# A change to a kernel

A Trainium2 kernel in raw Bass. Each change is traced through the code before it is run; then its result is given, and at the end why.

## The inputs

The reference program's inputs, by name, type and shape:

~~~text
L0_attn_a_x: float32 [8, 256, 128]
L0_attn_a_Wr: float32 [128, 128]
L0_attn_a_Wk: float32 [128, 128]
L0_attn_a_Wv: float32 [128, 128]
L0_attn_a_Wo: float32 [128, 128]
L0_attn_a_decay: float32 [128]
L0_attn_a_ln_w: float32 [128]
L0_attn_b_rotation_params: float32 [16, 8]
L0_attn_b_entangle_params: float32 [16, 8]
L0_ffn_gate_w: float32 [128, 8]
L0_ffn_gate_b: float32 [8]
L0_ffn_w1: float32 [8, 128, 256]
L0_ffn_b1: float32 [8, 256]
L0_ffn_w2: float32 [8, 256, 128]
L0_ffn_b2: float32 [8, 128]
L1_attn_a_time_decay: float32 [16, 1]
L1_attn_a_time_first: float32 [16, 1]
L1_attn_a_time_mix: float32 [1, 1, 128]
L1_attn_a_Wk: float32 [128, 128]
L1_attn_a_Wv: float32 [128, 128]
L1_attn_a_Wr: float32 [128, 128]
L1_attn_a_Wo: float32 [128, 128]
L1_attn_b_A_log: float32 [128, 16]
L1_attn_b_W_xdt: float32 [64, 128]
L1_attn_b_b_xdt: float32 [64]
L1_attn_b_W_dt: float32 [128, 64]
L1_attn_b_b_dt: float32 [128]
L1_attn_b_W_B: float32 [16, 128]
L1_attn_b_b_B: float32 [16]
L1_attn_b_W_C: float32 [16, 128]
L1_attn_b_b_C: float32 [16]
L1_attn_b_D: float32 [128]
L1_ffn_gamma: float32 [128]
L1_ffn_beta: float32 [128]
L1_ffn_w_q: float32 [2048, 128]
L1_ffn_keys: float32 [8, 32, 2, 128]
L1_ffn_key_in: float32 [1024, 128]
L1_ffn_key_out: float32 [1024, 128]
~~~

## The kernel

This version passes the check below. Parts that the changes do not touch are left out, as marked.

~~~python
import concourse.bass as bass
from concourse import mybir
from contextlib import ExitStack
F32 = mybir.dt.float32
F32R = mybir.dt.float32r
BF16 = mybir.dt.bfloat16
F16 = mybir.dt.float16
U32 = mybir.dt.uint32
ALU = mybir.AluOpType
ACT = mybir.ActivationFunctionType
AX = mybir.AxisListType
B, T, D = 8, 256, 128
N = B * T
NT = N // 128
CW = 512
NC = N // CW
BPC = CW // T
HEADS, HD = 16, 8
E, HID, TOPE = 8, 256, 2
HT = HID // 128
NS, DTR = 16, 64
PH, NK = 8, 32
TOPK = 8
NE = NK * NK
ET = NE // 128
LN_EPS, RMS_EPS, BN_EPS = 1e-5, 1e-6, 1e-5
W_STEP, W_ROWS = 32, 96
# ... lines 28 to 31 left out
def along(a, n):
    return a.unsqueeze(len(a.shape)).broadcast_to([*a.shape, n])
def across(a, n):
    return a.unsqueeze(len(a.shape) - 1).broadcast_to([*a.shape[:-1], n, a.shape[-1]])
class Norm:
# ... lines 37 to 83 left out
    def dve_chunk(self, e, c):
        k = self.k
        e.wait_ge(self.rstd_ready, c + 1)
        e.tensor_tensor(k.zT[:, chunk(c)], k.bank[c][:, :], k.rstd[:, c % 2, :],
# ... lines 88 to 92 left out
def high_part(e, dst, src):
    return e.tensor_scalar(dst.bitcast(U32), src.bitcast(U32), CUT, CUT, ALU.logical_shift_right, ALU.logical_shift_left)
def product(e, out, w, x, start=True, stop=True):
    pairs = ((0, 0), (0, 1), (1, 0))
    for i, (a, b) in enumerate(pairs):
        mm = e.matmul(out, w[a], x[b], start=start and i == 0, stop=stop and i == len(pairs) - 1)
    return mm
# ... lines 100 to 109 left out
    def sb(name, shape, dt=F32):
        return made(nc.sbuf_tensor(f"{name}_{k.stage}", shape, dt))
    def sem(name):
        sems.append(nc.alloc_semaphore(name=f"{name}_{k.stage}"))
        return sems[-1]
    return ctx, sb, sem
def load_the_rest(e, t, k, raw):
# ... lines 117 to 119 left out
        e.dma_start(raw.w[:, j, :], t[name]).then_inc(raw.w_loaded, 16)
    e.dma_start(raw.key_in[:, :, :], t["L1_ffn_key_in"].rearrange("(s p) d -> p s d", p=128)).then_inc(raw.keys_loaded, 16)
    kr = t["L1_ffn_keys"].rearrange("(g h) n p c -> g (h n) p c", g=2)
# ... lines 123 to 129 stand in the diff
    def row(v, lo, n):
        return raw.small[v:v + 1, 0, lo:lo + n]
    for v, name in ((V_BDT, "L1_attn_b_b_dt"), (V_D, "L1_attn_b_D"), (V_GAMMA, "L1_ffn_gamma"), (V_BETA, "L1_ffn_beta")):
        e.dma_start(row(v, 0, D), t[name].rearrange("(a n) -> a n", a=1)).then_inc(raw.small_loaded, 16)
    for v, name in ((V_ROT, "L0_attn_b_rotation_params"), (V_ENT, "L0_attn_b_entangle_params")):
        e.dma_start(row(v, 0, D), t[name].rearrange("(o h) d -> o (h d)", o=1)).then_inc(raw.small_loaded, 16)
    e.dma_start(row(V_MIX, 0, D), t["L1_attn_a_time_mix"].rearrange("a b n -> (a b) n")).then_inc(raw.small_loaded, 16)
# ... lines 137 to 146 left out
    for s in range(0, W_ROWS, W_STEP):
        e.dma_start(k.b2[s:s + E, :], t["L0_ffn_b2"]).then_inc(raw.rest_loaded, 16)
class Raw:
    def __init__(self, sb, sem):
# ... lines 151 to 153 left out
        self.key_in = sb("key_in_nat", [128, ET, D])
        self.keys = sb("keys_nat", [128, 2, 2, 128])
        self.wq = sb("wq_nat", [128, 2 * PH, D])
        self.small = sb("small_nat", [128, 4, 128])
        self.w1, self.w1cut = sb("w1", [128, E, HID]), sb("w1cut", [128, E, HID])
        self.w2, self.w2cut = sb("w2", [128, E * HT, D]), sb("w2cut", [128, E * HT, D])
        self.by_head = sb("by_head", [128, HEADS])
        self.w_loaded, self.keys_loaded, self.small_loaded = sem("w_loaded"), sem("keys_loaded"), sem("small_loaded")
        self.experts_loaded, self.rest_loaded = sem("experts_loaded"), sem("rest_loaded")
def copy_groups(e, engine, k, groups, which, packed, done):
    for g in which:
# ... lines 165 to 169 left out
        if engine == "scalar":
            e.activation(dst, src, ACT.Copy).then_inc(done, 1)
        else:
            e.tensor_copy(dst, src).then_inc(done, 1)
def setup(nc, k, t, raw):
    ctx, sb, sem = phase(nc, k)
    with ctx:
# ... lines 177 to 181 left out
        with nc.Block() as block:
# ... lines 183 to 195 left out
            def _(e):
                e.memset(k.ident[:, :], 0.0).then_inc(filled, 1)
                e.memset(k.mean[:, :], 1.0 / D).then_inc(filled, 1)
# ... lines 199 to 211 left out
                e.tensor_copy(k.iota_f[:, :], k.iota_i[:, :]).then_inc(const, 1)
                e.wait_ge(const, 4)
            @block.tensor
            def _(e):
                e.wait_ge(const, 1)
                for c in range(NC):
                    e.wait_ge(load_x[c], 16)
                    for j in range(4):
                        mm = e.transpose(k.bank[c][:, j * 128:(j + 1) * 128], xin[:, 4 * c + j, :], k.ident[:, :])
                    mm.then_inc(packed, 1)
# ... lines 222 to 224 left out
def prepare(nc, k, raw):
    ctx, sb, sem = phase(nc, k)
    with ctx:
# ... lines 228 to 234 left out
        groups = [keysT[:, :, :], k.w1T[:, :, :], k.key_inT[:, chunk(0)], k.key_inT[:, chunk(1)], k.smallT[:, :, :]]
        with nc.Block() as block:
            @block.gpsimd
            def _(e):
                e.wait_ge(raw.small_loaded, 16 * 17)
                for r in (32, 64):
                    e.tensor_copy(raw.small[r:r + 1, 3, :].rearrange("o (h d) -> o h d", h=HEADS),
                                  along(raw.by_head[r:r + 1, :], HD)).then_inc(spread, 1)
            @block.tensor
            def _(e):
                e.wait_ge(raw.keys_loaded, 16 * 4)
                e.wait_ge(raw.w_loaded, 16 * 4)
                for g in range(len(groups)):
# ... lines 248 to 250 left out
                    for j in range(4):
                        mm = e.transpose(k.bank[g][:, j * 128:(j + 1) * 128], sources[g][j], k.ident[:, :])
                    mm.then_inc(packed, 1)
                e.wait_ge(copied, 1)
                for p in range(2):
                    for h in range(PH):
                        s = p * PH + h
                        mm = e.matmul(k.bank[7][:, s * NK:(s + 1) * NK], raw.wq[:, s, :],
                                      keysT[:, p, h * NK:(h + 1) * NK], start=True, stop=True)
                mm.then_inc(multiplied, 1)
            @block.scalar
            def _(e):
                copy_groups(e, "scalar", k, groups, range(1, len(groups), 2), packed, copied_act)
                e.wait_ge(multiplied, 1)
                e.activation(k.M[:, :], k.bank[7][:, :], ACT.Copy).then_inc(copied_act, 1)
            @block.vector
            def _(e):
                copy_groups(e, "vector", k, groups, range(0, len(groups), 2), packed, copied)
                e.wait_ge(copied, 3)
                e.tensor_scalar(k.qscale[:, :], k.vec(V_ROT), k.vec(V_ENT), float(1.0 / HD ** 0.5),
                                ALU.mult, ALU.mult).then_inc(fold, 1)
# ... lines 272 to 278 stand in the diff
        xout = sb("xout", [128, NT, D])
        turned, copied, stored = sem("turned"), sem("copied"), sem("stored")
        outr = out.rearrange("b (s p) d -> p (b s) d", p=128)
        with nc.Block() as block:
            @block.tensor
            def _(e):
                for c in range(NC):
                    for j in range(4):
                        mm = e.transpose(k.bank[c][:, j * 128:(j + 1) * 128],
                                         k.xT[:, (4 * c + j) * 128:(4 * c + j + 1) * 128], k.ident[:, :])
                    mm.then_inc(turned, 1)
# ... lines 290 to 301 left out
def decay_attention(nc, k, t, raw):
    ctx, sb, sem = phase(nc, k)
    with ctx:
# ... lines 305 to 317 left out
        lg_ready, rs_ready, yn_ready, o_ready, x_done = sem("lg_ready"), sem("rs_ready"), sem("yn_ready"), sem("o_ready"), sem("x_done")
# ... lines 319 to 435 left out
def mixture(nc, k):
    ctx, sb, sem = phase(nc, k)
    with ctx:
# ... lines 439 to 456 left out
        expert_done, x_done = sem("expert_done"), sem("x_done")
# ... lines 458 to 462 left out
        def wait(e, s, v):
            if not (isinstance(v, int) and v <= 0):
                e.wait_ge(s, v)
# ... lines 466 to 470 left out
        with nc.Block() as block:
            @block.gpsimd
            def _(e):
# ... lines 474 to 485 left out
                def body(c):
                    for x in range(E):
                        for s in range(HT):
                            wait(e, high_ready, c * JT + x * HT + s + 1)
                            wait(e, expert_done, c * E + (x - 3))
                            e.tensor_tensor(hl[:, x % 4, s, :], h[:, x % 4, s, :], hcut[:, x % 4, s, :],
                                            ALU.subtract).then_inc(low_ready, 1)
                every_chunk(e, body)
            @block.tensor
            def _(e):
# ... lines 496 to 515 left out
                def second(c, x):
# ... lines 517 to 519 left out
                    for s in range(HT):
                        wait(e, hh_ready, c * JT + x * HT + s + 1)
                        wait(e, low_ready, c * JT + x * HT + s + 1)
                        mm = product(e, k.bank[SUM][:, :], [a[:, x, s, :] for a in (k.w2h, k.w2l)],
# ... lines 524 to 527 left out
                for t in range(NT):
                    mm = e.transpose(k.bank[W0][:, t * E:(t + 1) * E], gate[:, t * 128:(t + 1) * 128], k.ident[0:E, 0:E])
# ... lines 530 to 533 left out
                for c in range(NC):
                    for q in range(4):
                        mm = e.transpose(k.bank[W0 + c][0:W_ROWS, q * 128:(q + 1) * 128], part[:, 4 * c + q, :], k.ident[:, :])
# ... lines 537 to 542 left out
                def body(c):
                    end = isinstance(c, int) and c == NC - 1
                    for x in range(E):
                        if not (end and x + AHEAD >= E):
                            first(c + (x + AHEAD) // E, (x + AHEAD) % E)
                        if not (end and x + 2 >= E):
                            spread(c + (x + 2) // E, (x + 2) % E)
                        second(c, x)
                every_chunk(e, body)
            @block.scalar
            def _(e):
# ... lines 554 to 578 left out
                def body(c):
                    end = isinstance(c, int) and c == NC - 1
                    for x in range(E):
                        round_high(c, x)
                        if not (end and x + AHEAD >= E):
                            relu(c + (x + AHEAD) // E, (x + AHEAD) % E)
                every_chunk(e, body)
            @block.vector
            def _(e):
# ... lines 588 to 616 left out
                number = k.iota_f[:, 0:E].unsqueeze(1).broadcast_to([128, NT, E])
# ... lines 618 to 638 left out
                def add(c):
# ... lines 640 to 642 left out
                def body(c):
                    for x in range(E):
                        wait(e, w_mm, c * E + x + 1)
                        for s in range(HT):
                            wait(e, h_ready, c * JT + x * HT + s + 1)
                            e.tensor_tensor(h[:, x % 4, s, :], k.bank[W0 + x % 2][:, :], h[:, x % 4, s, :],
                                            ALU.mult).then_inc(hw_ready, 1)
                        for s in range(HT):
                            wait(e, hh_ready, (c * E + x - 3) * HT)
                            wait(e, low_ready, (c * E + x - 3) * HT)
                            wait(e, hw_ready, c * JT + x * HT + s + 1)
                            high_part(e, hcut[:, x % 4, s, :], h[:, x % 4, s, :]).then_inc(high_ready, 1)
                        if x == 0 and not (isinstance(c, int) and c == 0):
                            add(c - 1)
# ... lines 657 to 660 left out
QK_ROWS = 6 * HD
HC = HD + 1
COLS, CB = 4, 32
MAX_ROWS = 3
HALF = HEADS // 2
# ... lines 666 to 671 left out
def head_attention(nc, k):
    ctx, sb, sem = phase(nc, k)
    with ctx:
# ... lines 675 to 686 left out
        both = sb("both", [128, 2, T])
# ... lines 688 to 696 left out
        recip_ready, o_ready, o_turned, x_done = sem("recip_ready"), sem("o_ready"), sem("o_turned"), sem("x_done")
# ... lines 698 to 701 left out
        def wait(e, s, v):
            if not (isinstance(v, int) and v <= 0):
                e.wait_ge(s, v)
        with nc.Block() as block:
# ... lines 706 to 807 left out
            def _(e):
                ln.pe(e)
                for c in range(NC):
# ... lines 811 to 813 left out
                    for j in range(4):
                        mm = e.transpose(k.bank[4 + c % 2][:, j * 128:(j + 1) * 128],
# ... lines 816 to 818 left out
                def scores_for_max(b, n):
# ... lines 820 to 823 left out
                    for x in range(2):
                        mm = e.matmul(k.bank[a][:, x * T:(x + 1) * T],
# ... lines 826 to 828 left out
                def turn_max(b):
                    wait(e, max_ready, (b + 1) * G1)
                    wait(e, x_done, b - 1)
                    for s in range(2):
                        mm = e.transpose(k.bank[7][0:HEADS, s * 128:(s + 1) * 128], m[:, s, :], k.ident[:, :])
                    mm.then_inc(mt_ready, 1)
                def scores(b, g):
# ... lines 836 to 839 left out
                    for j in range(2):
                        for a in range(2):
                            rows = slice(64 * a, 64 * a + QK_ROWS + MAX_ROWS)
                            mm = e.matmul(k.psum[:, 2 + 2 * (g % 2) + a, j * T:(j + 1) * T],
# ... lines 844 to 846 left out
                def values(b, u, g):
# ... lines 848 to 851 left out
                    for j in range(2):
                        for a in range(2):
                            h = head(g, a)
                            c = h // 2
                            mm = e.matmul(k.bank[6][c * CB:(c + 1) * CB, a * T:(a + 1) * T], Vh[:, u, j, HALF * a + h, :],
                                          P[:, g % 2, a, j, :], start=(g % 4 == 0 and j == 0), stop=(g % 4 == 3 and j == 1))
                    mm.then_inc(pv_group, 1)
                def turn_both(b):
# ... lines 860 to 862 left out
                    for i in range(2):
                        for r in range(2):
                            mm = e.transpose(k.bank[7][:, (2 * i + r) * 128:(2 * i + r + 1) * 128],
                                             both[:, r, i * 128:(i + 1) * 128], k.ident[:, :])
                    mm.then_inc(both_turned, 1)
                def turn_out(b):
                    wait(e, o_ready, b + 1)
                    for i in range(2):
                        mm = e.transpose(k.bank[7][:, i * 128:(i + 1) * 128], o[:, i, :], k.ident[:, :])
# ... lines 872 to 900 left out
            def _(e):
# ... lines 902 to 952 left out
                def add(b):
# ... lines 954 to 968 left out
def time_mix_attention(nc, k):
    ctx, sb, sem = phase(nc, k)
    with ctx:
# ... lines 972 to 982 left out
        w1_ready, w_ready, prep, step, kv_ready, y_ready, o_ready, x_done = sem("w1_ready"), sem("w_ready"), sem("prep"), sem("step"), sem("kv_ready"), sem("y_ready"), sem("o_ready"), sem("x_done")
# ... lines 984 to 988 left out
        with nc.Block() as block:
# ... lines 990 to 1023 left out
            def _(e):
# ... lines 1025 to 1035 left out
                def weights(c):
                    e.wait_ge(kc_ready, c + 1)
                    if c >= 2:
                        e.wait_ge(step, (c - 2) * DVE_STEPS + DVE_STEPS)
                        e.wait_ge(en_ready, c - 1)
                        e.wait_ge(den_ready, 2 * (c - 1))
                    e.activation(ek[:, c % 2, :], kc[:, c % 2, :], ACT.Exp).then_inc(ek_ready, 1)
                    e.wait_ge(ek_ready, c + 1)
                    e.activation(en[:, c % 2, :], ek[:, c % 2, :], ACT.Identity, scale=now[:, 0:1],
                                 bias=floor[:, 0:1]).then_inc(en_ready, 1)
# ... lines 1046 to 1062 left out
            def _(e):
# ... lines 1064 to 1082 left out
                def add(c):
# ... lines 1084 to 1115 left out
def state_space(nc, k):
    ctx, sb, sem = phase(nc, k)
    with ctx:
# ... lines 1119 to 1134 left out
        h_ready, hc_ready, y_mm, zd_ready, x_done, a_now_ready = sem("h_ready"), sem("hc_ready"), sem("y_mm"), sem("zd_ready"), sem("x_done"), sem("a_now_ready")
        pick_ready, mid_moved, restart = sem("pick_ready"), sem("mid_moved"), sem("restart")
        def wait(e, s, v):
            if not (isinstance(v, int) and v <= 0):
                e.wait_ge(s, v)
# ... lines 1140 to 1149 left out
        with nc.Block() as block:
# ... lines 1151 to 1222 left out
            def _(e):
# ... lines 1224 to 1256 left out
                def state(n, s):
                    wait(e, a_now_ready, n + 1)
                    for c in range(NC):
# ... lines 1260 to 1262 left out
                        e.activation(Bs[:, c, :], k.bank[c % 2][:, :], ACT.Copy).then_inc(bs_ready, 1)
# ... lines 1264 to 1268 left out
            def _(e):
                e.wait_ge(picked, 4)
                e.tensor_copy(pick[:, :, :], along(one_of[:, :], 128)).then_inc(pick_ready, 1)
# ... lines 1272 to 1274 left out
                def steps_in(c):
# ... lines 1276 to 1281 left out
                    e.tensor_scalar(v[:, u, :], k.bank[2 + u][:, :], k.vec(V_BDT), None, ALU.add).then_inc(v_ready, 1)
# ... lines 1283 to 1285 left out
                def steps_out(c):
# ... lines 1287 to 1290 left out
                    e.scalar_tensor_tensor(out=dt[:, chunk(c)], in0=v[:, u, :], scalar=0.0, in1=neg[:, u, :],
                                           op0=ALU.max, op1=ALU.add).then_inc(dt_ready, 1)
                    e.wait_ge(dt_ready, c + 1)
                    e.tensor_tensor(dtu[:, chunk(c)], dt[:, chunk(c)], k.zT[:, chunk(c)], ALU.mult).then_inc(dtu_ready, 1)
# ... lines 1295 to 1299 left out
                def column(n, s):
                    wait(e, ab_ready, (n - 1) * NC)
                    e.tensor_copy(a_now[:, s:s + 1], k.A[:, bass.ds(n, 1)]).then_inc(a_now_ready, 1)
                def state(n, s):
                    if not (isinstance(n, int) and n == NS - 1):
                        column(n + 1, 1 - s)
                    for c in range(NC):
# ... lines 1307 to 1310 left out
                        e.tensor_tensor_scan(h[:, c, :], Ab[:, c, :], Bu[:, c, :], 0.0, ALU.mult, ALU.add).then_inc(h_ready, 1)
# ... lines 1312 to 1318 left out
                for c in range(NC):
                    e.scalar_tensor_tensor(out=k.zT[:, chunk(c)], in0=k.zT[:, chunk(c)], scalar=k.vec(V_D),
                                           in1=k.xT[:, chunk(c)], op0=ALU.mult, op1=ALU.add).then_inc(zd_ready, 1)
                for c in range(NC):
                    e.wait_ge(zd_ready, c + 1)
                    e.wait_ge(y_mm, (NS - 1) * NC + c + 1)
                    e.tensor_tensor(k.xT[:, chunk(c)], k.bank[4 + c][:, :], k.zT[:, chunk(c)], ALU.add).then_inc(x_done, 1)
PAIRS = NT // 2
PW = 256
PK = PH * TOPK
FOLDS = 4
OW = 64
QW = 32
# ... lines 1332 to 1345 stand in the diff
        cand, cand_key = sb("cand", [128, 2 * PH, CAND]), sb("cand_key", [128, CAND, 2 * PH], F16)
        best, pos, posf = sb("best", [128, 2 * PH, 8]), sb("pos", [128, 2 * PH, 8], U32), sb("posf", [128, TOPK, 2 * PH], F16)
        hit = sb("hit", [128, CAND, TOPK, 2 * PH], F16)
        expert_i = sb("expert_i", [128, 2 * PK], U32)
        split_i, split = sb("split_i", [128, 2, 2 * PK], U32), sb("split", [128, 2, 2 * PK])
        shifted, ex = sb("shifted", [128, 2 * PH, 8]), sb("ex", [128, 2 * PH, 8])
        total, share = sb("total", [128, 2 * PH]), sb("share", [128, 2 * PH, 8])
# ... lines 1353 to 1364 stand in the diff
        expert_i_ready, split_i_ready, split_ready = sem("expert_i_ready"), sem("split_i_ready"), sem("split_ready")
        shifted_ready, ex_ready, total_ready, share_ready = sem("shifted_ready"), sem("ex_ready"), sem("total_ready"), sem("share_ready")
        turned, turned_out, turned_out_part, low_share, at_ready = sem("turned"), sem("turned_out"), sem("turned_out_part"), sem("low_share"), sem("at_ready")
        rows_ready, oh_ready, outer_mm, wg_ready, out_mm, x_done, settled, folded = sem("rows_ready"), sem("oh_ready"), sem("outer_mm"), sem("wg_ready"), sem("out_mm"), sem("x_done"), sem("settled"), sem("folded")
        high_out, joined = sem("high_out"), sem("joined")
        def wait(e, s, v):
            if not (isinstance(v, int) and v <= 0):
                e.wait_ge(s, v)
        def last(p, n=1):
            return isinstance(p, int) and p + n >= PAIRS
# ... lines 1375 to 1378 left out
        def loop(e, body):
            body(0)
            with e.Fori(1, PAIRS - 2) as p:
                body(p)
            body(PAIRS - 2)
            body(PAIRS - 1)
        with nc.Block() as block:
            @block.tensor
            def _(e):
                ln.pe(e)
                def sim(p):
                    wait(e, xn_ready, p + 1)
                    for t in range(2):
                        n = sim_use(p) + t
                        wait(e, a_used, n - 1)
                        e.matmul(k.bank[A0 + t][:, :], xn[:, t * 128:(t + 1) * 128], k.M[:, :],
                                 start=True, stop=True).then_inc(a_mm, 1)
# ... lines 1396 to 1405 stand in the diff
                    wait(e, share_ready, p + 1)
                    wait(e, turned_out, p)
                    wait(e, low_share, p)
                    for i, src in enumerate((split[:, 0, :], split[:, 1, :], share[:, :, :].rearrange("p a b -> p (a b)"))):
                        mm = e.transpose(k.bank[TB][:, i * 128:(i + 1) * 128], src, k.ident[:, :])
# ... lines 1411 to 1431 stand in the diff
                sim(1)
                turn(0)
                def body(p):
                    if not last(p, 2):
                        sim(p + 2)
                    activations(p)
                    outer(p, 0)
                    outer(p, 1)
# ... lines 1440 to 1450 stand in the diff
                e.activation(bn_scale[:, :], bn_log[:, :], ACT.Exp, scale=-0.5).then_inc(bn_rstd, 1)
                def sims_out(p):
                    wait(e, topi_ready, p)
                    for t in range(2):
                        wait(e, a_mm, sim_use(p) + t + 1)
                        e.activation(sims[:, t, :], k.bank[A0 + t][:, :], ACT.Copy).then_inc(a_used, 1)
                def gelus(p):
# ... lines 1458 to 1464 stand in the diff
                    wait(e, cand_key_ready, p)
                    e.activation(topf[:, 0, :, :], topi[:, 0, :, :], ACT.Copy, scale=float(NK)).then_inc(topf_ready, 1)
                    e.activation(topf[:, 1, :, :], topi[:, 1, :, :], ACT.Copy).then_inc(topf_ready, 1)
                def positions(p):
                    wait(e, pos_ready, p + 1)
                    wait(e, hit_ready, p)
                    e.activation(posf[:, :, :].rearrange("p b a -> p a b"), pos[:, :, :], ACT.Copy).then_inc(posf_ready, 1)
# ... lines 1472 to 1475 left out
                def parts_out(p):
                    wait(e, split_i_ready, p + 1)
                    wait(e, turned, p)
# ... lines 1479 to 1485 stand in the diff
                def highs_out(p, a):
                    for q in range(2):
# ... lines 1488 to 1498 stand in the diff
                exponentials(0)
                parts_out(0)
                numbers(1)
                positions(1)
                def body(p):
                    if not last(p, 2):
                        sims_out(p + 2)
                    gelus(p)
                    highs_out(p, 0)
                    if not last(p):
                        exponentials(p + 1)
                    highs_out(p, 1)
                    if not last(p):
                        parts_out(p + 1)
                    if not last(p, 2):
                        numbers(p + 2)
                        positions(p + 2)
# ... lines 1516 to 1525 stand in the diff
                    at = 0
                    for (x0, x1), (y0, y1) in RUNS:
                        nx, ny = x1 - x0, y1 - y0
                        i = e.tensor_tensor(out(at, nx, ny), x[:, :, x0:x1].unsqueeze(3).broadcast_to([128, 2 * PH, nx, ny]),
                                            y[:, :, y0:y1].unsqueeze(2).broadcast_to([128, 2 * PH, nx, ny]), ALU.add)
                        at += nx * ny
                    return i
                def sums(p):
                    wait(e, tops_ready, p + 1)
                    wait(e, pos_ready, p)
                    runs(tops[:, 0, :, :], tops[:, 1, :, :],
                         lambda at, nx, ny: cand[:, :, at:at + nx * ny].rearrange("p h (a b) -> p h a b", a=nx)).then_inc(cand_ready, 1)
                def keys(p):
                    wait(e, topf_ready, 2 * p + 2)
                    wait(e, picked, p)
                    runs(topf[:, 0, :, :], topf[:, 1, :, :],
                         lambda at, nx, ny: cand_key[:, at:at + nx * ny, :].rearrange("p (a b) h -> p h a b", a=nx)).then_inc(cand_key_ready, 1)
# ... lines 1543 to 1546 left out
                def body(p):
                    if not last(p, 2):
                        sums(p + 2)
                        keys(p + 2)
                loop(e, body)
            @block.vector
            def _(e):
                for c in range(NC):
                    ln.dve_chunk(e, c)
                    e.wait_ge(ln.z_ready, c + 1)
                    i = e.bn_stats(stats[:, c, :], k.zT[:, chunk(c)])
                i.then_inc(bn, 1)
                e.wait_ge(bn, 1)
                e.bn_aggr(mv[:, :], stats[:, :, :]).then_inc(bn, 1)
                e.wait_ge(bn_rstd, 2)
                e.tensor_scalar(bn_scale[:, :], bn_scale[:, :], k.vec(V_GAMMA), None, ALU.mult).then_inc(bn, 1)
                e.wait_ge(bn, 3)
                e.tensor_scalar(bn_bias[:, :], mv[:, 0:1], bn_scale[:, 0:1], -1.0, ALU.mult, ALU.mult).then_inc(bn, 1)
                e.wait_ge(bn, 4)
                e.tensor_scalar(bn_bias[:, :], bn_bias[:, :], k.vec(V_BETA), None, ALU.add).then_inc(bn, 1)
                e.wait_ge(bn, 5)
                def normalise(p):
                    wait(e, a_mm, sim_use(p - 1) + 2 if not (isinstance(p, int) and p == 0) else 0)
                    e.tensor_scalar(xn[:, :], k.zT[:, bass.ds(p * PW, PW)], bn_scale[:, 0:1], bn_bias[:, 0:1],
                                    ALU.mult, ALU.add).then_inc(xn_ready, 1)
# ... lines 1572 to 1581 left out
                def top_numbers(p):
# ... lines 1583 to 1585 left out
                    for t in range(2):
                        for w in range(2):
                            for h in range(PH):
                                g = (w * PH + h) * NK
                                i = e.max_index(topi[:, w, t * PH + h, :], tops[:, w, t * PH + h, :], sims[:, t, g:g + NK])
                    i.then_inc(topi_ready, 1)
                def top_sums(p):
                    wait(e, cand_ready, p + 1)
                    e.sem_inc(settled, 1)
                    for g in range(2 * PH):
# ... lines 1596 to 1600 left out
                    for g in range(2 * PH):
# ... lines 1602 to 1604 left out
                    e.tensor_tensor(shifted[:, :, :], best[:, :, :], best[:, :, 0:1].broadcast_to([128, 2 * PH, 8]),
                                    ALU.subtract).then_inc(shifted_ready, 1)
                def pick(p):
                    wait(e, posf_ready, p + 1)
                    wait(e, cand_key_ready, p + 1)
                    e.tensor_tensor(hit[:, :, :, :].rearrange("p c k h -> p c (k h)"), number[:, :, :],
                                    across(posf[:, :, :].rearrange("p k h -> p (k h)"), CAND), ALU.is_equal).then_inc(hit_ready, 1)
                    wait(e, hit_ready, p + 1)
                    e.tensor_tensor(hit[:, :, :, :], hit[:, :, :, :],
                                    cand_key[:, :, :].unsqueeze(2).broadcast_to([128, CAND, TOPK, 2 * PH]), ALU.mult).then_inc(picked, 1)
                    wait(e, picked, p + 1)
                    n, left = 0, CAND
                    while left > 2:
                        half = left // 2
                        e.tensor_tensor(hit[:, 0:half, :, :], hit[:, 0:half, :, :], hit[:, left - half:left, :, :], ALU.add).then_inc(folded, 1)
                        left -= half
                        n += 1
                        wait(e, folded, FOLDS * p + n)
                def experts(p):
                    wait(e, folded, FOLDS * (p + 1))
                    e.tensor_tensor(expert_i[:, :].rearrange("p (h k) -> p k h", k=TOPK), hit[:, 0, :, :], hit[:, 1, :, :],
# ... lines 1626 to 1633 stand in the diff
                    e.reciprocal(total[:, :], total[:, :]).then_inc(total_ready, 1)
                    wait(e, total_ready, 2 * p + 2)
                    wait(e, turned, p)
# ... lines 1637 to 1679 stand in the diff
                normalise(1)
# ... lines 1681 to 1687 stand in the diff
                top_numbers(1)
                top_sums(1)
                def body(p):
                    if not last(p, 2):
                        normalise(p + 2)
                    low_part(p)
                    share_rows(p)
                    one_hot(p, 0)
                    if not (isinstance(p, int) and p == 0):
                        add(p - 1)
                    one_hot(p, 1)
                    if not last(p):
                        pick(p + 1)
                    join(p, 0)
                    if not last(p):
                        experts(p + 1)
                    weigh(p, 0)
                    if not last(p, 2):
                        top_keys(p + 2)
                    join(p, 1)
                    weigh(p, 1)
                    if not last(p, 2):
                        top_numbers(p + 2)
                        top_sums(p + 2)
                loop(e, body)
                add(PAIRS - 1)
def build(nc, t, out, stages):
    ctx = ExitStack()
    with ctx:
        def sb(name, shape, dt=F32):
            return ctx.enter_context(nc.sbuf_tensor(name, shape, dt))
        k = Kit()
        k.psum = ctx.enter_context(nc.psum_tensor("psum", [128, 8, CW], F32))
        k.bank = [k.psum[:, i, :] for i in range(8)]
        k.xT, k.zT = sb("xT", [128, N]), sb("zT", [128, N])
        k.ident, k.mean, k.centre = sb("ident", [128, 128]), sb("mean", [128, 128]), sb("centre", [128, 128])
        k.iota_i, k.iota_f = sb("iota_i", [128, 128], mybir.dt.int32), sb("iota_f", [128, 128])
        k.eps_ln, k.eps_rms = sb("eps_ln", [128, 1]), sb("eps_rms", [128, 1])
# ... lines 1726 to 1732 stand in the diff
        k.A, k.qscale, k.one_minus_mix = sb("A", [128, NS]), sb("qscale", [128, 1]), sb("one_minus_mix", [128, 1])
        k.sq, k.logv, k.rstd = sb("sq", [128, 2, CW]), sb("logv", [128, 2, CW]), sb("rstd", [128, 2, CW])
# ... lines 1735 to 1752 left out
_INS = ['L0_attn_a_x', 'L0_attn_a_Wr', 'L0_attn_a_Wk', 'L0_attn_a_Wv', 'L0_attn_a_Wo', 'L0_attn_a_decay',
# ... lines 1754 to 1758 left out
        'L1_ffn_gamma', 'L1_ffn_beta', 'L1_ffn_w_q', 'L1_ffn_keys', 'L1_ffn_key_in', 'L1_ffn_key_out']
# ... lines 1760 to 1774 left out
~~~

## The check

Each version is built for the chip and then run in the instruction-level simulator with its race detector on. The run must end, and the outputs must be finite and agree with the reference within bounds. A version can fail by a data race, a semaphore race, a deadlock, NaN or inf, wrong values, a read of memory that it has not written, or a refusal by the build. The simulator fills memory that was never written with NaN and refuses most reads of bytes that still belong to an earlier tile.

## Change 1, to the kernel above

~~~diff
--- before.py
+++ after.py
@@ -123,7 +123,8 @@
     for g in range(2):
         e.dma_start(raw.keys[:, g, :, :], kr[g]).then_inc(raw.keys_loaded, 16)
     e.dma_start(raw.wq[:, :, :], t["L1_ffn_w_q"].rearrange("(s p) d -> p s d", p=128)).then_inc(raw.keys_loaded, 16)
-    e.dma_start(k.key_out[:, :, :], t["L1_ffn_key_out"].rearrange("(s p) d -> p s d", p=128)).then_inc(raw.rest_loaded, 16)
+    for r in (0, LOW):
+        e.dma_start(k.key_out[r:r + LOW, :, :], t["L1_ffn_key_out"].rearrange("(s p) d -> p s d", p=LOW)).then_inc(raw.rest_loaded, 16)
     e.dma_start(k.gate_w[:, :], t["L0_ffn_gate_w"]).then_inc(raw.rest_loaded, 16)
     e.dma_start(k.gate_b[:, :], t["L0_ffn_gate_b"].rearrange("(n a) -> n a", a=1)).then_inc(raw.rest_loaded, 16)
     e.dma_start(k.A[:, :], t["L1_attn_b_A_log"]).then_inc(raw.rest_loaded, 16)
@@ -272,7 +273,7 @@
                 e.tensor_scalar(k.one_minus_mix[:, :], k.vec(V_MIX), -1.0, 1.0, ALU.mult, ALU.add).then_inc(fold, 1)
             @block.sync
             def _(e):
-                e.wait_ge(raw.rest_loaded, 16 * 7)
+                e.wait_ge(raw.rest_loaded, 16 * 8)
 def store(nc, k, out):
     ctx, sb, sem = phase(nc, k)
     with ctx:
@@ -1332,14 +1333,15 @@
 QUARTERS = 4
 RUNS = (((0, 1), (0, 8)), ((1, 2), (0, 4)), ((2, 4), (0, 2)), ((4, 8), (0, 1)))
 CAND = sum((x1 - x0) * (y1 - y0) for (x0, x1), (y0, y1) in RUNS)
-HI = NE // 128
+LOW = 64
+HI = NE // LOW
 def product_keys(nc, k):
     ctx, sb, sem = phase(nc, k)
     with ctx:
         ln = Norm(k, sem, "pk")
         stats, mv = sb("stats", [128, NC, 6]), sb("mv", [128, 2])
         bn_scale, bn_bias, bn_log, bn_eps = sb("bn_scale", [128, 1]), sb("bn_bias", [128, 1]), sb("bn_log", [128, 1]), sb("bn_eps", [128, 1])
-        low_no, number = sb("low_no", [128, 128, OW], F16), sb("number", [128, CAND, 128], F16)
+        low_no, number = sb("low_no", [128, LOW, OW], F16), sb("number", [128, CAND, 128], F16)
         xn = sb("xn", [128, PW])
         sims = sb("sims", [128, 2, 2 * PH * NK])
         tops, topi, topf = sb("tops", [128, 2, 2 * PH, 8]), sb("topi", [128, 2, 2 * PH, 8], U32), sb("topf", [128, 2, 2 * PH, 8], F16)
@@ -1353,12 +1355,12 @@
         lowT, highT = sb("lowT", [128, 128], F16), sb("highT", [128, 128], F16)
         shareT = sb("shareT", [128, 2, 128], F16)
         at_high = sb("at_high", [128, HI, 128], F16)
-        rows = sb("rows", [128, 2, 2, HI, 128], F16)
-        high_part_of = sb("high_part_of", [128, 2, 2, HI, QW])
-        onehot = sb("onehot", [128, 2, 128, OW], F16)
-        G, WG = sb("G", [128, ET, PW]), sb("WG", [128, ET, PW])
+        rows = sb("rows", [128, 2, HI, 128], F16)
+        high_part_of = sb("high_part_of", [128, 2, HI, QW])
+        onehot = sb("onehot", [128, 2, LOW, OW], F16)
+        G, WG = sb("G", [128, HI, 128]), sb("WG", [128, HI, 128])
         A0, TB, O0, XB = 0, 2, 3, 7
-        bn, bn_rstd, low_made, numbers_made, rows_zero = sem("bn"), sem("bn_rstd"), sem("low_made"), sem("numbers_made"), sem("rows_zero")
+        bn, bn_rstd, low_made, numbers_made, eps_set = sem("bn"), sem("bn_rstd"), sem("low_made"), sem("numbers_made"), sem("eps_set")
         xn_ready, a_mm, a_used, tops_ready, topi_ready = sem("xn_ready"), sem("a_mm"), sem("a_used"), sem("tops_ready"), sem("topi_ready")
         cand_ready, cand_key_ready, topf_ready, best_ready, pos_ready = sem("cand_ready"), sem("cand_key_ready"), sem("topf_ready"), sem("best_ready"), sem("pos_ready")
         posf_ready, hit_ready, picked = sem("posf_ready"), sem("hit_ready"), sem("picked")
@@ -1396,10 +1398,11 @@
                 def activations(p):
                     for t in range(4):
                         wait(e, a_used, gelu_use(p) + t - 1)
-                        for j in range(2):
-                            mm = e.matmul(k.bank[A0 + t % 2][:, j * PW:(j + 1) * PW],
-                                          k.key_inT[:, (2 * t + j) * 128:(2 * t + j + 1) * 128],
-                                          k.zT[:, bass.ds(p * PW, PW)], start=True, stop=True)
+                        for j in range(4):
+                            for r in range(2):
+                                mm = e.matmul(k.bank[A0 + t % 2][r * LOW:(r + 1) * LOW, j * 128:(j + 1) * 128],
+                                              k.key_inT[:, (4 * t + j) * LOW:(4 * t + j + 1) * LOW],
+                                              k.zT[:, p * PW + r * 128:p * PW + (r + 1) * 128], start=True, stop=True)
                         mm.then_inc(a_mm, 1)
                 def turn(p):
                     wait(e, split_ready, p + 1)
@@ -1411,21 +1414,25 @@
                     mm.then_inc(turned, 1)
                 def outer(p, a):
                     wait(e, oh_ready, 2 * p + a + 1)
-                    wait(e, rows_ready, 2 * p + 2)
+                    wait(e, rows_ready, p + 1)
                     for q in range(2):
                         done = QUARTERS * p + 2 * a + q
                         wait(e, joined, done - 1)
                         for i in range(QW):
                             n = q * QW + i
-                            at = q * QW + i
-                            mm = e.matmul(k.psum[:, O0 + at // 16, (at % 16) * 4 * HI:(at % 16 + 1) * 4 * HI], onehot[:, a, :, n],
-                                          rows[:, :, :, :, a * OW + n], start=True, stop=True)
+                            for r in range(2):
+                                half = slice(r * LOW, (r + 1) * LOW)
+                                mm = e.matmul(k.psum[half, O0 + n // 16, (n % 16) * 2 * HI:(n % 16 + 1) * 2 * HI], onehot[half, a, :, n],
+                                              rows[half, :, :, a * OW + n], start=True, stop=True)
                         mm.then_inc(outer_mm, 1)
                 def out(p):
                     wait(e, wg_ready, 2 * p + 2)
                     wait(e, x_done, p)
-                    for j in range(ET):
-                        mm = e.matmul(k.bank[XB][:, 0:PW], k.key_out[:, j, :], WG[:, j, :], start=(j == 0), stop=(j == ET - 1))
+                    for j in range(HI):
+                        for r in range(2):
+                            half = slice(r * LOW, (r + 1) * LOW)
+                            mm = e.matmul(k.bank[TB if r == 0 else XB][:, 384:512], k.key_out[half, j, :], WG[half, j, :],
+                                          start=(j == 0), stop=(j == HI - 1))
                     mm.then_inc(out_mm, 1)
                 e.wait_ge(ln.z_ready, NC)
                 sim(0)
@@ -1440,11 +1447,12 @@
                     if not last(p):
                         turn(p + 1)
                     out(p)
-                loop(e, body)
+                for p in range(PAIRS):
+                    body(p)
             @block.scalar
             def _(e):
                 ln.act(e)
-                e.wait_ge(rows_zero, 1)
+                e.wait_ge(eps_set, 1)
                 e.wait_ge(bn, 2)
                 e.activation(bn_log[:, :], mv[:, 1:2], ACT.Ln, bias=bn_eps[:, 0:1]).then_inc(bn_rstd, 1)
                 e.wait_ge(bn_rstd, 1)
@@ -1458,7 +1466,7 @@
                     wait(e, wg_ready, 2 * p)
                     for t in range(4):
                         wait(e, a_mm, gelu_use(p) + t + 1)
-                        e.activation(G[:, 2 * t:2 * t + 2, :], k.bank[A0 + t % 2].rearrange("p (a n) -> p a n", a=2),
+                        e.activation(G[:, 4 * t:4 * t + 4, :], k.bank[A0 + t % 2].rearrange("p (a n) -> p a n", a=4),
                                      ACT.Gelu).then_inc(a_used, 1)
                 def numbers(p):
                     wait(e, topi_ready, p + 1)
@@ -1479,7 +1487,7 @@
                     e.activation(split[:, :, :], split_i[:, :, :], ACT.Copy).then_inc(split_ready, 1)
                     wait(e, turned, p + 1)
                     wait(e, oh_ready, 2 * p)
-                    wait(e, rows_ready, 2 * p)
+                    wait(e, rows_ready, p)
                     e.activation(shareT[:, 0, :], k.bank[TB][:, 256:384], ACT.Copy).then_inc(turned_out_part, 1)
                     e.activation(highT[:, :], k.bank[TB][:, 128:256], ACT.Copy).then_inc(turned_out_part, 1)
                     e.activation(lowT[:, :], k.bank[TB][:, 0:128], ACT.Copy).then_inc(turned_out, 1)
@@ -1488,11 +1496,11 @@
                         n = QUARTERS * p + 2 * a + q
                         wait(e, outer_mm, n + 1)
                         wait(e, joined, n - 1)
-                        e.activation(high_part_of[:, q, :, :, :],
-                                     k.psum[:, O0 + 2 * q:O0 + 2 * q + 2, :].rearrange("p b (n s t j) -> p s t j (b n)", s=2, t=2, j=HI)[:, 0],
+                        e.activation(high_part_of[:, q, :, :],
+                                     k.psum[:, O0 + 2 * q:O0 + 2 * q + 2, :].rearrange("p b (n s j) -> p s j (b n)", s=2, j=HI)[:, 0],
                                      ACT.Copy).then_inc(high_out, 1)
                 sims_out(0)
-                e.activation(low_no[:, :, :], along(k.iota_f[:, :], OW), ACT.Copy).then_inc(low_made, 1)
+                e.activation(low_no[:, :, :], along(k.iota_f[:, 0:LOW], OW), ACT.Copy).then_inc(low_made, 1)
                 numbers(0)
                 sims_out(1)
                 positions(0)
@@ -1516,10 +1524,8 @@
                 loop(e, body)
             @block.gpsimd
             def _(e):
-                e.memset(bn_eps[:, :], BN_EPS).then_inc(rows_zero, 1)
-                e.wait_ge(rows_zero, 1)
-                e.memset(rows[:, :, :, :, :], 0.0).then_inc(rows_zero, 1)
-                e.wait_ge(rows_zero, 2)
+                e.memset(bn_eps[:, :], BN_EPS).then_inc(eps_set, 1)
+                e.wait_ge(eps_set, 1)
                 e.tensor_copy(number[:, :, :], along(k.iota_f[:, 0:CAND], 128)).then_inc(numbers_made, 1)
                 e.wait_ge(numbers_made, 1)
                 def runs(x, y, out):
@@ -1626,8 +1632,8 @@
                                     ALU.add).then_inc(expert_i_ready, 1)
                     wait(e, expert_i_ready, p + 1)
                     wait(e, split_ready, p)
-                    e.tensor_scalar(split_i[:, 0, :], expert_i[:, :], 127, None, ALU.bitwise_and)
-                    e.tensor_scalar(split_i[:, 1, :], expert_i[:, :], 7, None, ALU.logical_shift_right).then_inc(split_i_ready, 1)
+                    e.tensor_scalar(split_i[:, 0, :], expert_i[:, :], LOW - 1, None, ALU.bitwise_and)
+                    e.tensor_scalar(split_i[:, 1, :], expert_i[:, :], 6, None, ALU.logical_shift_right).then_inc(split_i_ready, 1)
                     wait(e, ex_ready, p + 1)
                     e.tensor_reduce(total[:, :], ex[:, :, :], AX.X, ALU.add).then_inc(total_ready, 1)
                     wait(e, total_ready, 2 * p + 1)
@@ -1637,43 +1643,40 @@
                     e.tensor_tensor(share[:, :, :], ex[:, :, :], along(total[:, :], 8), ALU.mult).then_inc(share_ready, 1)
                 def low_part(p):
                     wait(e, turned_out, p + 1)
-                    wait(e, rows_ready, 2 * p)
+                    wait(e, rows_ready, p)
                     e.tensor_tensor(shareT[:, 1, :], k.bank[TB][:, 256:384], shareT[:, 0, :], ALU.subtract).then_inc(low_share, 1)
                 def share_rows(p):
-                    wait(e, rows_ready, 2 * p)
+                    wait(e, rows_ready, p)
                     e.tensor_tensor(at_high[:, :, :], number[:, 0:HI, :], across(highT[:, :], HI), ALU.is_equal).then_inc(at_ready, 1)
                     wait(e, at_ready, p + 1)
                     wait(e, low_share, p + 1)
                     wait(e, outer_mm, QUARTERS * p)
-                    for t in range(2):
-                        half = slice(64 * t, 64 * t + 64)
-                        e.tensor_tensor(rows[half, :, t, :, :], at_high[half, :, :].unsqueeze(1).broadcast_to([64, 2, HI, 128]),
-                                        across(shareT[half, :, :], HI), ALU.mult).then_inc(rows_ready, 1)
+                    e.tensor_tensor(rows[:, :, :, :], at_high[:, :, :].unsqueeze(1).broadcast_to([128, 2, HI, 128]),
+                                    across(shareT[:, :, :], HI), ALU.mult).then_inc(rows_ready, 1)
                 def one_hot(p, a):
                     wait(e, outer_mm, QUARTERS * (p - 1) + 2 * a + 2)
-                    e.tensor_tensor(onehot[:, a, :, :], low_no[:, :, :], across(lowT[:, a * OW:(a + 1) * OW], 128),
+                    e.tensor_tensor(onehot[:, a, :, :], low_no[:, :, :], across(lowT[:, a * OW:(a + 1) * OW], LOW),
                                     ALU.is_equal).then_inc(oh_ready, 1)
                 def weights(a):
-                    return WG[:, :, :].rearrange("p j (t n) -> p t j n", t=2)[:, :, :, a * OW:(a + 1) * OW]
+                    return WG[:, :, a * OW:(a + 1) * OW]
                 def join(p, a):
                     if a == 0:
                         wait(e, out_mm, p)
                     for q in range(2):
                         n = QUARTERS * p + 2 * a + q
                         wait(e, high_out, n + 1)
-                        e.tensor_tensor(weights(a)[:, :, :, q * QW:(q + 1) * QW],
-                                        k.psum[:, O0 + 2 * q:O0 + 2 * q + 2, :].rearrange("p b (n s t j) -> p s t j (b n)", s=2, t=2, j=HI)[:, 1],
-                                        high_part_of[:, q, :, :, :], ALU.add).then_inc(joined, 1)
+                        e.tensor_tensor(weights(a)[:, :, q * QW:(q + 1) * QW],
+                                        k.psum[:, O0 + 2 * q:O0 + 2 * q + 2, :].rearrange("p b (n s j) -> p s j (b n)", s=2, j=HI)[:, 1],
+                                        high_part_of[:, q, :, :], ALU.add).then_inc(joined, 1)
                 def weigh(p, a):
                     if a == 0:
                         wait(e, a_used, gelu_use(p) + 4)
                     wait(e, joined, QUARTERS * p + 2 * a + 2)
-                    g = G[:, :, :].rearrange("p j (t n) -> p t j n", t=2)[:, :, :, a * OW:(a + 1) * OW]
-                    e.tensor_tensor(weights(a), weights(a), g, ALU.mult).then_inc(wg_ready, 1)
+                    e.tensor_tensor(weights(a), weights(a), G[:, :, a * OW:(a + 1) * OW], ALU.mult).then_inc(wg_ready, 1)
                 def add(p):
                     wait(e, out_mm, p + 1)
-                    e.tensor_tensor(k.xT[:, bass.ds(p * PW, PW)], k.bank[XB][:, 0:PW], k.xT[:, bass.ds(p * PW, PW)],
-                                    ALU.add).then_inc(x_done, 1)
+                    x = k.xT[:, bass.ds(p * PW, PW)].rearrange("p (r n) -> p r n", r=2)
+                    e.tensor_tensor(x, k.psum[:, TB:XB + 1:XB - TB, 384:512], x, ALU.add).then_inc(x_done, 1)
                 normalise(0)
                 top_keys(0)
                 top_numbers(0)
@@ -1681,7 +1684,6 @@
                 top_sums(0)
                 e.wait_ge(low_made, 1)
                 e.wait_ge(numbers_made, 1)
-                e.wait_ge(rows_zero, 2)
                 top_keys(1)
                 pick(0)
                 experts(0)
@@ -1726,7 +1728,7 @@
         k.w0T, k.w1T = sb("w0T", [128, 4, 128]), sb("w1T", [128, 4, 128])
         k.vec0 = sb("vec0", [128, 2])
         k.smallT = sb("smallT", [128, 4, 128])
-        k.key_inT, k.key_out, k.M = sb("key_inT", [128, NE]), sb("key_out", [128, ET, D]), sb("M", [128, 2 * PH * NK])
+        k.key_inT, k.key_out, k.M = sb("key_inT", [128, NE]), sb("key_out", [128, HI, D]), sb("M", [128, 2 * PH * NK])
         k.w1h, k.w1l = sb("w1h", [128, E, HID], F32R), sb("w1l", [128, E, HID], F32R)
         k.w2h, k.w2l = sb("w2h", [128, E, HT, D], F32R), sb("w2l", [128, E, HT, D], F32R)
         k.gate_w, k.gate_b, k.b2 = sb("gate_w", [128, E]), sb("gate_b", [E, 1]), sb("b2", [W_ROWS, D])
~~~

### Trace

1. Hunks in the diff's order.
- `load_the_rest`: `k.key_out` is loaded by two DMAs, one per 64-partition half, on `raw.rest_loaded`.
- `prepare`: the sync wait goes from 7 to 8 DMAs.
- Constants and tiles: `LOW = 64`, `HI` 8 to 16. `low_no`, `rows`, `high_part_of`, `onehot`, `G` and `WG` are reshaped. `rows_zero` becomes `eps_set`.
- PE `activations`: 64-row outputs in banks 0 and 1, with a plain slice of `zT`.
- PE `outer`: two products on 64x64 tiles per `n` into banks 3 to 6; `rows_ready` counts one per pair.
- PE `out`: two accumulation groups, columns 384:512 of banks `TB` (2) and `XB` (7).
- PE loop: unrolled over `PAIRS`.
- ACT: `eps_set`, `gelus`, `parts_out`, `highs_out`, `low_no`.
- Pool: the memset of `rows` is removed.
- DVE: split by 63 and 6; `low_part`, `share_rows`, `one_hot`, `join`, `weigh`, `add` (reads banks 2 and 7); one wait dropped.
- `build`: `key_out` is [128, HI, D].

2. Does the DMA count agree? The old increments on `rest_loaded` are `key_out`, `gate_w`, `gate_b`, `A` and three for `b2` (s = 0, 32, 64), which is 7. One more gives 8. The source view with p=64 is [64, 16, 128], which matches `k.key_out[r:r + LOW, :, :]`. `LOW` and `HI` are module names read at call time, so their later definition does no harm.

3. Space: per partition, `onehot` shrinks from 32768 to 16384 bytes and `low_no` from 16384 to 8192. `at_high` grows by 2048 and `key_out` by 4096. `rows`, `G`, `WG` and `high_part_of` keep their sizes. Within `product_keys` the total falls.

4. Is the new number split right? 1024 experts = 16 x 64, so `LOW - 1` masks the low 6 bits and a shift by 6 leaves 0..15. `number[:, 0:HI, :]` needs 16 rows and `CAND` is 8+4+4+4 = 20. `one_hot` compares `low_no` [128,64,64] with `lowT[:, a*OW:(a+1)*OW]` spread to the same shape. The shapes agree.

5. `activations`, t=0: `key_inT[:, j*64:(j+1)*64]` gives experts j*64+low on partitions r*64+low, columns j*128.., for tokens of half r. The fourth, t=3, reaches expert column 1024. `gelus` stores `G[:, 4t:4t+4, :]` from 4 x 128 columns, so G is [r*64+low, hi, token]. Output partitions begin at 0 and 64, legal column tiles. Both products have K=128, hence no row-tile question here.

6. `outer`: are undefined bytes of `rows` read now that the memset is gone? The old layout needed zeros in the blocks of the other half. The new `tensor_tensor(rows[:, :, :, :], ...)` writes all 128 partitions and all [2,16,128] elements, and `wait(e, rows_ready, p + 1)` precedes the matmuls. Closed. n=0 goes to bank 3 columns 0:32; n=15 to 480:512; n=63 to bank 6. The r=0 and r=1 products are different row tiles in one bank, but on quadrants 0-1 and 2-3. The Trainium skill's PSUM page reports the measured row-tile collision within one bank x quadrant, and its quote from AWS speaks of the whole bank, so a doubt remains, though not the main one.

7. `rows_ready` counting: per pair one increment. `outer` waits p+1, `parts_out(p)`, `low_part(p)` and `share_rows(p)` wait p. At p=0 these three skip; at p=1 they want pair 0's write. All printed waits are converted. `highs_out` and `join` view banks 3+2q and 4+2q as (b n) of 32 and s, j of 2 and 16: [128,16,32] against `weights(a)[:, :, q*32:...]`, equal.

8. PE unrolling: is any wait value changed? `wait` gets integers 0..7, and `last(p, 2)` is true at 6 and 7, as in `loop`. The bodies of `sim_use` and `gelu_use` are left out; nothing printed shows a different value for a middle integer. The plain slice of `zT` has integer bounds, which the unrolled loop gives.

9. `out`: who else uses bank `TB`? Previously `out` wrote only bank 7. Now r=0 writes bank 2, columns 384:512, all partitions. `turn` fills columns 0:384 of bank 2, ACT's `parts_out` reads these three parts, and DVE's `low_part` reads 256:384. Bytes are disjoint. The `start` of the new group clears bits, not data, so the transposed values survive. Is there an order, however?

10. PE order in `body(p)`: ..., `turn(p + 1)`, `out(p)`. `out(p)` waits only `wg_ready` 2p+2 and `x_done` p. `wg_ready` 2p+2 comes from DVE's `weigh(p, 1)`, which needs `joined` 4p+4, which needs `high_out` 4p+4, posted by ACT's `highs_out(p, 1)`. After that ACT runs `parts_out(p + 1)`: it waits `turned` p+2 and then reads bank 2 three times. Nothing in `out(p)` waits on `turned_out` or `turned_out_part`, so ACT's reads of bank 2 for pair p+1 are unordered with PE's writes of bank 2 for pair p.

11. DVE's `low_part(p + 1)` comes in `body(p + 1)`, after `weigh(p, 1)`. It waits `turned_out` p+2 and `rows_ready` p+1, not `out_mm`. The only DVE wait on `out_mm` p+1 is in `add(p)` and in `join(p + 1, 0)`, both later. `out(p)` does not wait `low_share` p+2. So PE's writes to bank 2 and DVE's read of bank 2 have no edge either way.

12. Do they meet in time? Take p=6. `last(6, 2)` is true, so after `weigh(6, 1)` DVE has no `top_numbers`, `top_sums` or `normalise(8)`, and at p=7 goes straight to `low_part(7)`. Its `turned_out` 8 depends on ACT's copies, which follow `turn(7)`, and PE meanwhile starts `out(6)` as soon as `wg_ready` reaches 14. The 32 fp32 matmuls, half to bank 2, then run beside `low_part(7)`. At p=0 the ACT copies of `parts_out(1)` may run beside `out(0)`.

13. Does a page close this on disjoint columns? The PSUM page says the opposite: a TensorE write with a ScalarE or VectorE read on one bank x quadrant collides at disjoint columns too, and guards must go by bank x quadrant. All four quadrants are touched on both sides here.

14. Remaining places. `add(p - 1)` reads banks 2 and 7 as `TB:XB + 1:XB - TB`, indices 2 and 7, one PSUM input plus `xT` in SBUF, legal. Against the later `turn(p + 1)`, that needs `share_ready` p+2, posted by DVE after `add(p - 1)` in its queue. `out(p)` waits `x_done` p, which protects both sums. The pair of `out` groups uses different banks for the two row tiles, and the last matmul carries `out_mm`; matmuls complete in program order.

15. Weighing: shapes, counts and values appear consistent, so the numbers themselves would likely be right. The fault is the accumulator moved into bank 2 without any order against pair p+1's readers of that bank, on two engines, with real overlap expected near the tail. A race detector that counts bank conflicts should stop there. The row-tile doubt of step 6 would fall under the same letter. Forecast: a PSUM bank conflict between `out(p)` and `parts_out(p + 1)` or `low_part(p + 1)`.

Verdict before the run: it fails with a data race (chance of passing: 14 in 100).

### Result

The version failed with a data race.

~~~text
PsumBankConflict: PSUM bank conflict (core 0): PE WRITE(psum) and the earlier Activation READ(psum) both use PSUM bank 2, partitions 0-31, and nothing orders them: the earlier instruction is Activation instruction #523 and engine PE is only synchronized with Activation instructions through #520.
Prior Instruction I-9698 : ACT Activation out=[dt.float16@lowT_7_set:[[128, 128], [1, 128]]] in=[dt.float32@psum_set+1024:[[4096, 128], [1, 128]], 0, 1, 0] func=ActivationFunctionType.Copy  update:S[turned_out_7]++1
Current Instruction I-7161 :  PE Matmult wait:S[wg_ready_7]>=2 out=[dt.float32@psum_set+1408:[[4096, 128], [1, 128]]] in=[dt.float32@WG_7_set:[[2048, 64], [1, 128]], dt.float32@key_out_set:[[2048, 64], [1, 128]]] start_tensor_calc=True stop_tensor_calc=False tile_size=(64, 128) tile_position=(0, 0) 
~~~

## Trying a fix

Step 10 found it: PE's `wg_ready_7` >= 2 is `out(0)`, writing bank 2 with `key_out`; Activation #523 is the `lowT` read in `parts_out(1)`, past PE's #520. Step 11's `low_part(1)` is equally unordered. The patch makes both readers finish first.

~~~diff
--- before.py
+++ after.py
@@ -1428,4 +1428,7 @@
                 def out(p):
                     wait(e, wg_ready, 2 * p + 2)
+                    if not last(p):
+                        wait(e, turned_out, p + 2)
+                        wait(e, low_share, p + 2)
                     wait(e, x_done, p)
                     for j in range(HI):
~~~

Both bank 2 readers of pair p+1 now finish before `out(p)` writes; the last pair has no next `turn`, so it skips these waits. The new risk is deadlock, but `low_part(p + 1)` needs only work PE queued before `out(p)`, and `add(p)` follows it. Printed counts agree. Likely remaining doubts are the unprinted lines and the row tiles of `outer`, whose quadrants differ. Chance of passing: 87 in 100.

The patched version passed the check.

The pass confirms that the two waits close the reported race and that no deadlock follows; the patched version was not run on a chip. The patch cures the fault and keeps the shared bank. `turned_out` adds nothing, since `low_part` waits on it before it posts `low_share`. Given up is the overlap of `out(p)` with `parts_out(p + 1)` and the DVE work up to `low_part(p + 1)`. The check asks for no other change.

## Why change 1 failed

The rule, from the message and the PSUM page, is that accesses of two different engines to one bank and quadrant need an order; disjoint columns do not help. Before the change `out` wrote bank 7 only, which `turn` and its readers do not touch. That page measures wrong reads and error 1004 when such accesses overlap, so on a chip the copies could read wrong data and the run could end with that error (not run).

The trace in hindsight. Steps 9, 10 and 13 decided it. The message confirms the ACT pair at p = 0, the case in the last sentence of step 12, and not near the tail that step 15 had in view. The DVE pair of step 11 is not reported; the code shows the same lack of order, and the wait on `low_share` removes it too.

Step 12 is loose in one label: after `weigh(6, 1)` DVE lacks "`normalise(8)`". That call belongs to the start of `body(6)`; the call skipped after `weigh(6, 1)`, at the start of `body(7)`, is `normalise(9)`. Its choice of p = 6 was also a guess about timing.

Step 6's doubt on two row tiles in one bank stands in the patched version as well, unsettled for a chip. Step 8 rests on left-out `sim_use` and `gelu_use`.

To carry over. When a matmul output moves into a PSUM bank that already holds other data, list every read and write by another engine in the same bank and quadrants, and find a semaphore path between each of them and the new write, in one direction or the other, since free columns in the bank give no protection.
